# A change to a kernel

A Trainium2 kernel in raw Bass. Each change is traced through the code before it is run; then its result is given, and at the end why.

## The inputs

From the reference program:

~~~python
kernel_name = 'mk_metaformer_d1_conv_nchw512_42a2f5'
~~~

The reference program's inputs, by name, type and shape:

~~~text
x: float32 [16, 512, 32, 32]
L0_conv_w_qkv: float32 [1536, 512]
L0_conv_w_proj: float32 [512, 512]
L0_conv_b_proj: float32 [512]
L0_ffn_fc1_w: float32 [2048, 512]
L0_ffn_fc1_b: float32 [2048]
L0_ffn_fc2_w: float32 [256, 2048]
L0_ffn_fc2_b: float32 [256]
~~~

## The kernel

This version passes the check below. Parts that the changes do not touch are left out, as marked.

~~~python
from contextlib import ExitStack
import concourse.bass as bass
from concourse import mybir
F32 = mybir.dt.float32
F32R = mybir.dt.float32r
F16 = mybir.dt.float16
I32 = mybir.dt.int32
ALU = mybir.AluOpType
ACT = mybir.ActivationFunctionType
AX = mybir.AxisListType
RMAX = bass.bass_isa.ReduceOp.max
P = 128
B = 16
C = 512
J = C // P
N = 1024
H = N // 2
HD = 64
HEADS = C // HD
PAIRS = HEADS // 2
CHUNKS = N // P
HID = 2048
G = HID // P
M2 = C // 2
MT = M2 // P
# ... lines 26 to 29 left out
E_SCALE = 32768.0
# ... lines 31 to 38 left out
    def __init__(self, sem, per, primed=False):
        self.sem, self.per, self.primed = sem, per, primed
    def at(self, b, n):
        return (b + (1 if self.primed else 0)) * self.per + n
def wait(eng, count, b, n):
    eng.wait_ge(count.sem, count.at(b, n))
class Norm:
    def __init__(self, nc, ctx, tag, eps, bank, ones):
        def sb(name, shape, dt=F32):
            return ctx.enter_context(nc.sbuf_tensor(f"{name}_{tag}", shape, dt))
        def cnt(name, per):
            return Count(ctx.enter_context(nc.semaphore(f"{name}_{tag}")), per)
# ... lines 51 to 63 left out
        self.centred = cnt("centred", 2)
# ... lines 65 to 77 left out
    def pool_sum(self, pool, x, b, h):
# ... lines 79 to 83 left out
        self.nc.gpsimd.tensor_tensor(self.pair_sum[:, :, :], x[:, 0:2, t], x[:, 2:4, t],
                                     ALU.add).then_inc(self.x_pair.sem, 1)
        wait(pool, self.x_pair, b, h + 1)
        self.nc.gpsimd.tensor_tensor(self.x_sum[:, h, :], self.pair_sum[:, 0, :], self.pair_sum[:, 1, :],
                                     ALU.add).then_inc(self.x_summed.sem, 1)
    def pe_mean(self, pe, b, h):
        wait(pe, self.x_summed, b, h + 1)
        if h and self.banks == 1:
            wait(pe, self.centred, b, h)
        elif not (isinstance(b, int) and b == 0):
            wait(pe, self.guess_err, b - 1, self.units)
        self.nc.tensor.matmul(self.half_bank(h), self.ones[:, :], self.x_sum[:, h, :], start=True,
                              stop=True).then_inc(self.mean.sem, 1)
    def dve_centre(self, dve, x, out, b, h):
        t = slice(h * H, h * H + H)
        wait(dve, self.mean, b, h + 1)
        self.nc.vector.tensor_tensor(out[:, :, t], x[:, :, t],
                                     self.half_bank(h).unsqueeze(1).broadcast_to((P, J, H)),
                                     ALU.subtract).then_inc(self.centred.sem, 1)
    def act_square(self, act, xc, b, h):
        t = slice(h * H, h * H + H)
        wait(act, self.centred, b, h + 1)
        if h:
            wait(act, self.sq_pair, b, h)
        self.nc.scalar.activation(self.sq[:, :, :], xc[:, :, t], ACT.Square).then_inc(self.squared.sem, 1)
    def pool_sq_sum(self, pool, b, h):
        wait(pool, self.squared, b, h + 1)
        if h:
            wait(pool, self.sq_summed, b, h)
        else:
            wait(pool, self.x_summed, b, 2)
        self.nc.gpsimd.tensor_tensor(self.pair_sum[:, :, :], self.sq[:, 0:2, :], self.sq[:, 2:4, :],
                                     ALU.add).then_inc(self.sq_pair.sem, 1)
        wait(pool, self.sq_pair, b, h + 1)
        self.nc.gpsimd.tensor_tensor(self.sq_sum[:, h, :], self.pair_sum[:, 0, :], self.pair_sum[:, 1, :],
                                     ALU.add).then_inc(self.sq_summed.sem, 1)
    def pe_var(self, pe, b, h):
        wait(pe, self.sq_summed, b, h + 1)
        if self.banks == 2:
            wait(pe, self.centred, b, h + 1)
        elif h:
            wait(pe, self.guess_err, b, h)
        else:
            wait(pe, self.centred, b, 2)
        self.nc.tensor.matmul(self.half_bank(h), self.ones[:, :], self.sq_sum[:, h, :], start=True,
                              stop=True).then_inc(self.var.sem, 1)
    def act_guess(self, act, b, u):
# ... lines 131 to 138 left out
        self.nc.scalar.activation(self.r0[:, :], self.r0[:, :], ACT.Exp,
                                  scale=-0.5).then_inc(self.guessed.sem, 1)
    def dve_newton(self, dve, b, u):
        nc = self.nc
        wait(dve, self.guessed, b, u + 1)
        nc.vector.tensor_tensor(self.m2r[:, :], self.r0[:, :], self.r0[:, :],
                                ALU.mult).then_inc(self.guess_sq.sem, 1)
        wait(dve, self.guess_sq, b, u + 1)
        nc.vector.scalar_tensor_tensor(self.m2r[:, :], self.unit_bank(), self.eps, self.m2r[:, :],
                                       ALU.add, ALU.mult).then_inc(self.guess_err.sem, 1)
        wait(dve, self.guess_err, b, u + 1)
        nc.vector.scalar_tensor_tensor(self.m2r[:, :], self.m2r[:, :], 3.0, self.r0[:, :],
                                       ALU.subtract, ALU.mult).then_inc(self.inv_dev.sem, 1)
def split3(nc, out, a_hi, a_lo, b_hi, b_lo, start, stop, skip=False):
# ... lines 153 to 159 stand in the diff
            return ctx.enter_context(nc.sbuf_tensor(name, shape, dt))
        def sem(name):
            return ctx.enter_context(nc.semaphore(name))
        def cnt(name, per, primed=False):
            return Count(sem(name), per, primed)
        wq_hi = sb("wq_hi", [P, J, 3 * C], F16)
# ... lines 166 to 176 stand in the diff
        ek_hi = sb("ek_hi", [P, PAIRS, N], F32R)
# ... lines 178 to 183 stand in the diff
        vn_lo = sb("vn_lo", [P, 2, C], F16)
        qv_hi = sb("qv_hi", [P, PAIRS, P], F32R)
        qv_lo = sb("qv_lo", [P, PAIRS, P], F32R)
        mt_hi = sb("mt_hi", [P, PAIRS, C], F32R)
        mt_lo = sb("mt_lo", [P, PAIRS, C], F32R)
# ... lines 189 to 194 stand in the diff
        k_bias = sb("k_bias", [P, PAIRS])
        k_sum = sb("k_sum", [P, PAIRS])
        k_inv = sb("k_inv", [P, PAIRS])
        k_gain = sb("k_gain", [P, PAIRS])
# ... lines 199 to 201 left out
        ring = [ctx.enter_context(nc.psum_tensor(f"ring{i}", [P, 2, H], F32)) for i in range(3)]
        qv_bank = ctx.enter_context(nc.psum_tensor("qv_bank", [P, PAIRS, P], F32))
        nbank = ctx.enter_context(nc.psum_tensor("norm_bank", [P, 1, H], F32))
# ... lines 205 to 213 stand in the diff
        xhi = cnt("xn_hi_ready", 2)
        xlo = cnt("xn_lo_ready", 2)
        k_full = cnt("k_full", PAIRS)
        k_maxed = cnt("k_maxed", PAIRS)
        k_biased = cnt("k_biased", PAIRS)
# ... lines 219 to 245 left out
        def batches(eng, body):
            with eng.Fori(0, B // 2 - 1) as i:
                for par in range(2):
                    body(i * 2 + par, par, False)
            for par in range(2):
# ... lines 251 to 264 stand in the diff
                    wait(sp, x1_r, b, 2 * half + 2)
                    sp.dma_start(x1_dram[b][:, j, :], xb[:, par, j, :]).then_inc(x1_stored.sem, 16)
# ... lines 267 to 272 stand in the diff
            nc.gpsimd.memset(ones[:, :], 1.0 / C).then_inc(consts, 1)
            nc.gpsimd.memset(norm.eps_col[:, :], LN_C_EPS).then_inc(consts, 1)
            nc.gpsimd.memset(qv_hi[:, :, :].bitcast(F32), 0.0).then_inc(consts, 1)
# ... lines 276 to 283 stand in the diff
                    norm.pool_sum(pool, xb[:, par, :, :], b, h)
            def xn_low(b, h):
                t = slice(h * H, h * H + H)
                wait(pool, xhi, b, h + 1)
                nc.gpsimd.tensor_tensor(xn_lo[:, :, t], xc[:, :, t], xn_hi[:, :, t],
                                        ALU.subtract).then_inc(xlo.sem, 1)
            def k_low(b, j):
                wait(pool, ek_hi_r, b, j + 1)
                nc.gpsimd.tensor_tensor(ek_lo[:, j, :], e_tmp[:, j % 2, :], ek_hi[:, j, :].bitcast(F32),
                                        ALU.subtract).then_inc(ek_lo_r.sem, 1)
            def v_low(b, t):
                wait(pool, vn_hi_r, b, t + 1)
# ... lines 296 to 301 stand in the diff
                xn_low(0, h)
            def body(b, par, last):
                more = not (last and par)
                k_low(b, 0)
                k_low(b, 1)
                if more:
# ... lines 308 to 315 stand in the diff
                    for h in range(2):
                        xn_low(b + 1, h)
            batches(pool, body)
        @block.scalar
# ... lines 320 to 330 stand in the diff
                if free is not None:
                    wait(act, k_full, free, PAIRS)
                nc.scalar.activation(xn_hi[:, :, t], xc[:, :, t], ACT.Copy).then_inc(xhi.sem, 1)
# ... lines 334 to 344 left out
            def k_high(b, j):
                wait(act, k_exp, b, j + 1)
                wait(act, o_full, b - 1, J)
                nc.scalar.activation(ek_hi[:, j, :], e_tmp[:, j % 2, :], ACT.Copy).then_inc(ek_hi_r.sem, 1)
            def q_high(b, t):
                wait(act, q_shift, b, t + 1)
                nc.scalar.activation(eq[:, t % 2, :], eq[:, t % 2, :], ACT.Exp,
                                     scale=un_scale).then_inc(q_exp.sem, 1)
# ... lines 353 to 356 left out
                    wait(act, qv_used, b, t - 1)
                nc.scalar.activation(eq_hi[:, t % 2, :], eq[:, t % 2, :], ACT.Copy,
                                     scale=E_SCALE).then_inc(eq_hi_r.sem, 1)
# ... lines 360 to 371 stand in the diff
                    k_tile(b, j, j)
                    k_high(b, j)
                for t in range(CHUNKS):
                    if more and t in (6, 7):
                        norm.act_guess(act, b + 1, t - 6)
# ... lines 377 to 384 stand in the diff
                wait(act, qv_used, b, CHUNKS)
                for d in range(2):
                    s = slice(d * HD, d * HD + HD)
                    nc.scalar.activation(qv_hi[s, :, s], qv_bank[s, :, s], ACT.Copy).then_inc(qv_hi_r.sem, 1)
                for p in range(PAIRS):
# ... lines 390 to 396 left out
                    nc.scalar.activation(mt_hi[:, p, :], ring[(12 + p // 2) % 3][:, p % 2, :], ACT.Copy,
                                         scale=k_gain[:, p:p + 1]).then_inc(mt_hi_r.sem, 1)
                if more:
                    for h in range(2):
                        xn_high(b + 1, h, b)
# ... lines 402 to 433 stand in the diff
                elif not (isinstance(b, int) and b == 0):
                    wait(dve, xs, b - 1, 2)
                norm.dve_newton(dve, b, h)
            def x_scale(b, h):
                t = slice(h * H, h * H + H)
                wait(dve, norm.inv_dev, b, h + 1)
                wait(dve, norm.squared, b, h + 1)
                nc.vector.scalar_tensor_tensor(
                    xc[:, :, t], xc[:, :, t], -0.5 * X_SCALE,
                    norm.m2r[:, :].unsqueeze(1).broadcast_to((P, J, H)), ALU.mult, ALU.mult).then_inc(xs.sem, 1)
            def centre(b, par, h):
                if h == 0:
                    wait(dve, xl, b, 16)
                dve_free = b
                norm.dve_centre(dve, xb[:, par, :, :], xc, dve_free, h)
            def k_tile(b, j, s):
                wait(dve, k_full, b, j + 1)
                nc.vector.reduce_max(k_max[:, j:j + 1], ring[s % 3][:, :, :].rearrange("p a n -> p (a n)"),
                                     AX.X).then_inc(k_maxed.sem, 1)
                wait(dve, k_maxed, b, j + 1)
                nc.vector.tensor_scalar(k_bias[:, j:j + 1], k_max[:, j:j + 1], un_scale, -1.0, ALU.mult,
                                        ALU.mult).then_inc(k_biased.sem, 1)
# ... lines 456 to 459 left out
            def q_shift_chunk(b, t):
                bank = ring[(t + 2) % 3][:, 0, :]
                wait(dve, q_full, b, t + 1)
                nc.vector.reduce_max(q_max[:, t % 2, :], heads(bank), AX.X).then_inc(q_maxed.sem, 1)
# ... lines 464 to 466 left out
                nc.vector.tensor_tensor(heads(eq[:, t % 2, :]), heads(bank), spread(q_max[:, t % 2, :]),
                                        ALU.subtract).then_inc(q_shift.sem, 1)
            def v_chunk(b, t):
                bank = ring[(t + 2) % 3][:, 1, :]
                wait(dve, q_exp, b, t + 1)
                nc.vector.reduce_sum(q_sum[:, t % 2, :], heads(eq[:, t % 2, :]), AX.X).then_inc(q_summed.sem, 1)
# ... lines 473 to 480 left out
                nc.vector.scalar_tensor_tensor(heads(vn[:, t % 2, :]), heads(bank), V_SCALE,
                                               spread(q_inv[:, t % 2, :]), ALU.mult,
                                               ALU.mult).then_inc(v_norm.sem, 1)
            def q_low(b, t):
                wait(dve, eq_hi_r, b, t + 1)
# ... lines 486 to 516 stand in the diff
                    nc.vector.tensor_tensor(qv_lo[s, :, s], qv_bank[s, :, s], qv_hi[s, :, s].bitcast(F32),
                                            ALU.subtract).then_inc(qv_lo_r.sem, 1)
                def k_gains(n, js):
# ... lines 520 to 522 left out
                    nc.vector.tensor_scalar(k_gain[:, js], k_inv[:, js], m_scale, None,
                                            ALU.mult).then_inc(k_gained.sem, 1)
                k_gains(1, slice(0, 3))
                k_tile(b, 3, 11)
                for p in range(PAIRS):
                    if p == 3:
                        k_gains(2, slice(3, 4))
                        wait(dve, ek_hi_r, b, PAIRS)
                        nc.vector.tensor_tensor(ek_lo[:, 3, :], e_tmp[:, 1, :], ek_hi[:, 3, :].bitcast(F32),
                                                ALU.subtract).then_inc(ek_last.sem, 1)
# ... lines 533 to 535 left out
                    nc.vector.scalar_tensor_tensor(mt_lo[:, p, :], ring[(12 + p // 2) % 3][:, p % 2, :],
                                                   k_gain[:, p:p + 1], mt_hi[:, p, :].bitcast(F32),
                                                   ALU.mult, ALU.subtract).then_inc(mt_lo_r.sem, 1)
                for j in range(J):
                    wait(dve, o_full, b, j + 1)
                    nc.vector.scalar_tensor_tensor(
                        xb[:, par, j, :], ring[(14 + j) % 3][:, :, :].rearrange("p a n -> p (a n)"),
                        bproj[:, j:j + 1], xb[:, par, j, :], ALU.add, ALU.add).then_inc(x1_r.sem, 1)
            batches(dve, body)
        @block.tensor
        def _(pe):
# ... lines 547 to 553 stand in the diff
                for c in range(J):
                    last = split3(nc, ring[s % 3][:, h, :], wq_hi[:, c, w], wq_lo[:, c, w], xn_hi[:, c, t],
                                  xn_lo[:, c, t], c == 0, c == J - 1)
# ... lines 557 to 575 left out
                last.then_inc(qv_used.sem, 1)
            for h in range(2):
# ... lines 578 to 583 stand in the diff
                wait(pe, x1_r, b - 1, 2)
                for h in range(2):
# ... lines 586 to 591 left out
                for t in range(CHUNKS):
                    if t == 0:
                        wait(pe, x1_r, b - 1, 4)
                    elif t < 3:
                        wait(pe, k_exp, b, t)
                    else:
                        wait(pe, v_norm, b, t - 2)
# ... lines 599 to 606 stand in the diff
                for h in range(2):
                    k = k_half(b, 2, 10, h)
# ... lines 609 to 615 left out
                for p in range(PAIRS):
# ... lines 617 to 620 left out
                    split3(nc, ring[(12 + p // 2) % 3][:, p % 2, :], qv_hi[:, p, :], qv_lo[:, p, :],
                           wp_hi[:, p, :], wp_lo[:, p, :], True, True).then_inc(m_full.sem, 1)
                for j in range(J):
# ... lines 624 to 628 left out
                    for p in range(PAIRS):
# ... lines 630 to 635 left out
                        for h in range(2):
                            t = slice(h * H, h * H + H)
                            last = split3(nc, ring[(14 + j) % 3][:, h, :], mt_hi[:, p, js], mt_lo[:, p, js],
# ... lines 639 to 645 stand in the diff
            return ctx.enter_context(nc.sbuf_tensor(name, shape, dt))
        def sem(name):
            return ctx.enter_context(nc.semaphore(name))
# ... lines 649 to 651 left out
        HB = 4
        w1_hi = sb("w1_hi", [P, MT, HID], F32R)
# ... lines 654 to 663 stand in the diff
        mean = sb("mean_row", [P, 2, N])
        gain = sb("gain", [P, N])
        pairc = sb("pairc", [P, MT, H])
        quad = sb("quad", [P, 2, MT, T2])
# ... lines 668 to 673 left out
        add = sb("add", [P, MT, N])
        interp = add[:, 0, :].rearrange("p (j m) -> p j m", j=J)
        hbank = [ctx.enter_context(nc.psum_tensor(f"hbank{i}", [P, T2], F32)) for i in range(HB)]
        obank = ctx.enter_context(nc.psum_tensor("obank", [P, MT, T2], F32))
# ... lines 678 to 683 stand in the diff
        w1_lo_r = sem("w1_lo_ready")
        w2_hi_r = sem("w2_hi_ready")
        w2_lo_r = sem("w2_lo_ready")
        xl = cnt("f_x_loaded", 16)
        meaned = cnt("mean_kept", 2)
# ... lines 689 to 706 left out
        def batches(eng, body):
# ... lines 708 to 711 left out
                    body(i * 2 + par, par, False, False)
            for par in range(2):
# ... lines 714 to 726 stand in the diff
                    wait(sp, z_r, b, 2 * half + 2)
                    sp.dma_start(out_dram[b][:, j, :], zb[:, par, j, :]).then_inc(z_stored[par].sem, 16)
            def body(b, par, last, first):
                if not (last and par):
                    wait(sp, scaled, b, J)
                    sp.dma_start(xb[:, :, :], x1_dram[b + 1]).then_inc(xl.sem, 16)
                if not first:
                    store(b - 1, 1 - par)
                if last and par:
                    store(b, par)
                    for k in range(2):
                        wait(sp, z_stored[k], b - par, 32)
            batches(sp, body)
        @block.gpsimd
        def _(pool):
# ... lines 742 to 748 stand in the diff
                t = slice(h * H, h * H + H)
                wait(pool, norm.centred, b, h + 1)
                if h:
                    wait(pool, quaded, b, h)
                nc.gpsimd.tensor_tensor(pairc[:, :, :], xb[:, 0:4:2, t], xb[:, 1:4:2, t],
# ... lines 754 to 760 stand in the diff
            def pre(b, par):
                sums(b, par)
                for h in range(2):
                    norm.pool_sq_sum(pool, b, h)
# ... lines 765 to 771 stand in the diff
                    pre(b + 1, 1 - par)
            batches(pool, body)
# ... lines 774 to 783 stand in the diff
            def keep_mean(b, par, h):
                wait(act, norm.centred, b, h + 1)
                nc.scalar.activation(mean[:, par, h * H:h * H + H], nbank[:, h, :], ACT.Copy).then_inc(meaned.sem, 1)
            def ll_high(b, par, free):
                wait(act, quaded, b, 2)
                if free is not None:
                    wait(act, h_full, free, G)
                nc.scalar.activation(ll_hi[:, :, :], quad[:, par, :, :], ACT.Copy,
                                     scale=-0.25).then_inc(ll_hi_r.sem, 1)
            def hidden(b, g):
# ... lines 794 to 796 left out
                else:
                    wait(act, h_lo_r, b - 1, G + g - 1)
# ... lines 799 to 801 left out
                if g >= 4:
                    wait(act, h_used, b, g - 3)
# ... lines 804 to 813 stand in the diff
                for g in range(G):
                    if more and g in MEAN_AT:
# ... lines 816 to 821 left out
                if more:
                    ll_high(b + 1, 1 - par, b)
            batches(act, body)
# ... lines 825 to 842 stand in the diff
                nc.vector.tensor_scalar(gain[:, :], norm.m2r[:, :], -0.5, 1.0, ALU.mult,
                                        ALU.add).then_inc(gained.sem, 1)
            def low_band(b, par, h):
                t = slice(h * H, h * H + H)
                t2 = slice(h * H // 2, h * H // 2 + H // 2)
                wait(dve, norm.inv_dev, b, 1)
                wait(dve, paired, b, h + 1)
                nc.vector.tensor_tensor(pairc[:, :, :], pairc[:, :, :],
                                        norm.m2r[:, t].unsqueeze(1).broadcast_to((P, MT, H)),
                                        ALU.mult).then_inc(pair_normed.sem, 1)
# ... lines 853 to 855 left out
                nc.vector.tensor_tensor(quad[:, par, :, t2], pairc[:, :, 0:H:2], pairc[:, :, 1:H:2],
                                        ALU.add).then_inc(quaded.sem, 1)
            def ll_low(b, par):
                wait(dve, ll_hi_r, b, 1)
                wait(dve, quaded, b, 2)
                nc.vector.scalar_tensor_tensor(ll_lo[:, :, :], quad[:, par, :, :], -0.25,
                                               ll_hi[:, :, :].bitcast(F32), ALU.mult,
                                               ALU.subtract).then_inc(ll_lo_r.sem, 1)
            def hidden_low(b, g):
                wait(dve, h_hi_r, b, g + 1)
                nc.vector.tensor_tensor(h_lo[:, g % 4, :], ht[:, g % 2, :], h_hi[:, g % 4, :].bitcast(F32),
                                        ALU.subtract).then_inc(h_lo_r.sem, 1)
            def result_change(b, par):
                wait(dve, h_used, b, G)
                for m in range(MT):
                    nc.vector.scalar_tensor_tensor(change[:, m, :], quad[:, par, m, :], 0.25,
                                                   obank[:, m, :], ALU.mult,
                                                   ALU.add).then_inc(changed.sem, 1)
                for m in range(MT):
                    wait(dve, changed, b, m + 1)
                    nc.vector.tensor_scalar(change[:, m, :], change[:, m, :], fc2b[:, m:m + 1], 0.5,
                                            ALU.add, ALU.mult).then_inc(halved.sem, 1)
            def result_add(b, par):
                wait(dve, meaned, b, 2)
                for m in range(MT):
                    wait(dve, halved, b, m + 1)
                    nc.vector.tensor_tensor(add[:, m, :].rearrange("p (t s) -> p t s", s=2),
                                            change[:, m, :].unsqueeze(2).broadcast_to((P, T2, 2)),
                                            mean[:, par, :].rearrange("p (t s) -> p t s", s=2),
                                            ALU.add).then_inc(added.sem, 1)
            def result(b, par, j):
                wait(dve, added, b, j // 2 + 1)
# ... lines 888 to 898 stand in the diff
                for g in range(G):
                    if not first and g == 0:
# ... lines 901 to 919 left out
                        result(b, par, j)
            batches(dve, body)
# ... lines 922 to 944 stand in the diff
                gs = slice(g * P, g * P + P)
                for m in range(MT):
                    last = split3(nc, hbank[g % HB][:, :], w1_hi[:, m, gs], w1_lo[:, m, gs], ll_hi[:, m, :],
                                  ll_lo[:, m, :], m == 0, m == MT - 1)
                last.then_inc(h_full.sem, 1)
            def fc2(b, g, first):
                wait(pe, h_lo_r, b, g + 1)
                if g == 0 and not first:
                    wait(pe, changed, b - 1, MT)
# ... lines 954 to 958 left out
            def body(b, par, last, first):
                more = not (last and par)
                wait(pe, ll_lo_r, b, 1)
                for g in range(G):
                    if more and g in MEAN_PE:
                        norm.pe_mean(pe, b + 1, MEAN_PE.index(g))
                    if more and g in VAR_PE:
                        if g == VAR_PE[0]:
                            wait(pe, meaned, b + 1, 2)
# ... lines 968 to 971 left out
                for g in range(G - LAG, G):
                    fc2(b, g, first)
# ... lines 974 to 982 stand in the diff
    from concourse.bass_utils import run_bass_kernel_spmd
    a = {k: np.ascontiguousarray(v) for k, v in inputs.items()}
    pos = np.arange(C, dtype=np.float32) / np.float32(C - 1) * np.float32(M2 - 1)
    at = np.clip(np.floor(pos).astype(np.int32), 0, M2 - 2)
    frac = (pos - at.astype(np.float32)).astype(np.float32)
    interp = np.zeros((C, M2), np.float32)
    interp[np.arange(C), at] = np.float32(1.0) - frac
    interp[np.arange(C), at + 1] = frac
    def tiles(w):
        return np.ascontiguousarray(w.reshape(-1, P, w.shape[1]).transpose(1, 0, 2))
    def by_tile(w, j):
# ... lines 994 to 1001 stand in the diff
        "interp": tiles(by_tile(interp, MT)),
        "fc2_t": tiles(by_tile(np.ascontiguousarray(a["L0_ffn_fc2_w"].T), MT)),
        "fc2_b": a["L0_ffn_fc2_b"].reshape(P, MT),
# ... lines 1005 to 1007 left out
    scratch = nc.dram_tensor("x1_scratch", (B, C, N), F32, kind="Internal").ap()
# ... lines 1009 to 1012 left out
~~~

## The check

Each version is built for the chip and then run in the instruction-level simulator with its race detector on. The run must end, and the outputs must be finite and agree with the reference within bounds. A version can fail by a data race, a semaphore race, a deadlock, NaN or inf, wrong values, a read of memory that it has not written, or a refusal by the build. The simulator fills memory that was never written with NaN and refuses most reads of bytes that still belong to an earlier tile.

## Change 1, to the kernel above

~~~diff
--- before.py
+++ after.py
@@ -153,7 +153,7 @@
     nc.tensor.matmul(out, a_hi, b_hi, start=start, stop=False, skip_group_check=skip)
     nc.tensor.matmul(out, a_hi, b_lo, start=False, stop=False, skip_group_check=skip)
     return nc.tensor.matmul(out, a_lo, b_hi, start=False, stop=stop, skip_group_check=skip)
-def attention(nc, x_dram, wqkv_dram, wproj_dram, bproj_dram, x1_dram):
+def attention(nc, xb, xc, handed, x_dram, wqkv_dram, wproj_dram, bproj_dram, x1_dram, fc1t_dram):
     ctx = ExitStack()
     with ctx:
         def sb(name, shape, dt=F32):
@@ -166,11 +166,6 @@
         wq_lo = sb("wq_lo", [P, J, 3 * C], F16)
         wp_hi = sb("wp_hi", [P, PAIRS, C], F32R)
         wp_lo = sb("wp_lo", [P, PAIRS, C], F32R)
-        xb = sb("xb", [P, 2, J, N])
-        stage = xb[:, :, :, :].rearrange("p a j n -> p (a j n)")
-        wq_st = stage[:, 0:J * 3 * C]
-        wp_st = stage[:, J * 3 * C:J * 3 * C + PAIRS * C]
-        xc = sb("xc", [P, J, N])
         xn_hi = sb("xn_hi", [P, J, N], F16)
         xn_lo = sb("xn_lo", [P, J, N], F16)
         e_tmp = sb("e_tmp", [P, 2, N])
@@ -178,6 +173,9 @@
         ek_lo = sb("ek_lo", [P, PAIRS, N], F32R)
         eq = sb("eq", [P, 2, C])
         vn = sb("vn", [P, 2, C])
+        qk_st = xb[:, 1, :, :]
+        v_st = e_tmp[:, :, :].rearrange("p a n -> p (a n)").rearrange("p (j n) -> p j n", j=J)
+        wp_st = [eq, vn]
         eq_hi = sb("eq_hi", [P, 2, C], F16)
         eq_lo = sb("eq_lo", [P, 2, C], F16)
         vn_hi = sb("vn_hi", [P, 2, C], F16)
@@ -189,6 +187,7 @@
         ones = sb("ones", [P, P])
         bproj = sb("bproj", [P, J])
         small = sb("small", [P, 8])
+        part_max = sb("part_max", [P, 2])
         row_max, all_max, exp_bits = small[:, 0:1], small[:, 1:2], small[:, 2:3]
         w_scale, un_scale, m_scale = small[:, 3:4], small[:, 4:5], small[:, 5:6]
         k_max = sb("k_max", [P, PAIRS])
@@ -205,9 +204,11 @@
         norm = Norm(nc, ctx, "a", LN_C_EPS, nbank, ones)
         w_in = sem("w_in")
         prep = sem("prep")
-        wq_hi_done = sem("wq_hi_done")
-        w_ready = sem("w_ready")
+        wp_in = sem("wp_in")
+        w_hi_done = sem("w_hi_done")
+        w_lo_done = sem("w_lo_done")
         consts = sem("consts")
+        maxed = sem("maxed")
         xl = cnt("x_loaded", 16)
         x1_stored = cnt("x1_stored", 32)
         xs = cnt("x_scaled", 2)
@@ -251,14 +252,15 @@
                 body(B - 2 + par, par, True)
         @block.sync
         def _(sp):
-            sp.dma_start(wq_st, wqkv_dram).then_inc(w_in, 16)
-            sp.dma_start(wp_st, wproj_dram).then_inc(w_in, 16)
-            sp.dma_start(bproj[:, :], bproj_dram).then_inc(w_in, 16)
-            sp.wait_ge(w_ready, 4)
-            for b in range(2):
-                if b:
-                    wait(sp, xl, b - 1, 16)
-                sp.dma_start(xb[:, b, :, :], x_dram[b]).then_inc(xl.sem, 16)
+            sp.dma_start(xb[:, 0, :, :], x_dram[0]).then_inc(xl.sem, 16)
+            sp.dma_start(qk_st, wqkv_dram[:, :, 0:2 * C]).then_inc(w_in, 16)
+            sp.dma_start(v_st, wqkv_dram[:, :, 2 * C:3 * C]).then_inc(w_in, 16)
+            for k in range(2):
+                sp.dma_start(wp_st[k][:, :, :], wproj_dram[:, 2 * k:2 * k + 2, :]).then_inc(wp_in, 16)
+            sp.dma_start(bproj[:, :], bproj_dram).then_inc(wp_in, 16)
+            sp.wait_ge(w_lo_done, 3)
+            wait(sp, xl, 0, 16)
+            sp.dma_start(xb[:, 1, :, :], x_dram[1]).then_inc(xl.sem, 16)
             def body(b, par, last):
                 for half in range(2):
                     j = slice(2 * half, 2 * half + 2)
@@ -267,6 +269,10 @@
                 wait(sp, x1_stored, b, 32)
                 if not last:
                     sp.dma_start(xb[:, par, :, :], x_dram[b + 2]).then_inc(xl.sem, 16)
+                elif par == 0:
+                    sp.dma_start(xb[:, 0, :, :], fc1t_dram[:, :, 0:HID // 2]).then_inc(handed, 16)
+                    wait(sp, xlo, b + 1, 2)
+                    sp.dma_start(xc[:, :, :], x1_dram[0]).then_inc(handed, 16)
             batches(sp, body)
         @block.gpsimd
         def _(pool):
@@ -276,8 +282,6 @@
             nc.gpsimd.memset(qv_lo[:, :, :].bitcast(F32), 0.0).then_inc(consts, 1)
             pool.sem_inc(ek_lo_r.sem, PAIRS - 1)
             pool.sem_inc(vn_lo_r.sem, CHUNKS)
-            pool.wait_ge(prep, 1)
-            nc.gpsimd.partition_all_reduce(all_max, row_max, P, RMAX).then_inc(prep, 1)
             def norm_sums(b, par):
                 wait(pool, xl, b, 16)
                 for h in range(2):
@@ -296,6 +300,8 @@
                 nc.gpsimd.tensor_tensor(vn_lo[:, t % 2, :], vn[:, t % 2, :], vn_hi[:, t % 2, :],
                                         ALU.subtract).then_inc(vn_lo_r.sem, 1)
             norm_sums(0, 0)
+            pool.wait_ge(prep, 1)
+            nc.gpsimd.partition_all_reduce(all_max, row_max, P, RMAX).then_inc(prep, 1)
             for h in range(2):
                 norm.pool_sq_sum(pool, 0, h)
             for h in range(2):
@@ -308,8 +314,8 @@
                     norm_sums(b + 1, 1 - par)
                 for t in range(1, CHUNKS):
                     v_low(b, t - 1)
-                    if more and t in (4, 5):
-                        norm.pool_sq_sum(pool, b + 1, t - 4)
+                    if more and t in (3, 4):
+                        norm.pool_sq_sum(pool, b + 1, t - 3)
                 v_low(b, CHUNKS - 1)
                 k_low(b, 2)
                 if more:
@@ -320,11 +326,9 @@
         def _(act):
             nc.scalar.preload_act_table_set("natural_log_exp_and_others")
             act.wait_ge(consts, 4)
-            act.wait_ge(prep, 5)
-            nc.scalar.activation(wq_hi[:, :, :], wq_st.rearrange("p (j n) -> p j n", j=J), ACT.Copy,
-                                 scale=w_scale).then_inc(wq_hi_done, 1)
-            nc.scalar.activation(wp_hi[:, :, :], wp_st.rearrange("p (j n) -> p j n", j=PAIRS),
-                                 ACT.Copy).then_inc(wq_hi_done, 1)
+            def qkv_high(part, staged):
+                nc.scalar.activation(wq_hi[:, :, part * C:part * C + C], staged, ACT.Copy,
+                                     scale=w_scale).then_inc(w_hi_done, 1)
             def xn_high(b, h, free):
                 t = slice(h * H, h * H + H)
                 wait(act, xs, b, h + 1)
@@ -360,12 +364,19 @@
             def v_high(b, t):
                 wait(act, v_norm, b, t + 1)
                 nc.scalar.activation(vn_hi[:, t % 2, :], vn[:, t % 2, :], ACT.Copy).then_inc(vn_hi_r.sem, 1)
-            for h in range(2):
-                norm.act_square(act, xc, 0, h)
+            norm.act_square(act, xc, 0, 0)
+            act.wait_ge(prep, 6)
+            qkv_high(1, qk_st[:, :, C:2 * C])
+            norm.act_square(act, xc, 0, 1)
+            qkv_high(0, qk_st[:, :, 0:C])
+            qkv_high(2, v_st)
             for h in range(2):
                 norm.act_guess(act, 0, h)
-            for h in range(2):
                 xn_high(0, h, None)
+            act.wait_ge(wp_in, 48)
+            for k in range(2):
+                nc.scalar.activation(wp_hi[:, 2 * k:2 * k + 2, :], wp_st[k][:, :, :],
+                                     ACT.Copy).then_inc(w_hi_done, 1)
             def body(b, par, last):
                 more = not (last and par)
                 for j in range(2):
@@ -377,8 +388,8 @@
                     q_high(b, t)
                     if t:
                         v_high(b, t - 1)
-                    if more and t in (3, 4):
-                        norm.act_square(act, xc, b + 1, t - 3)
+                    if more and t in (2, 3):
+                        norm.act_square(act, xc, b + 1, t - 2)
                 v_high(b, CHUNKS - 1)
                 k_tile(b, 2, 10)
                 k_high(b, 2)
@@ -402,32 +413,41 @@
             batches(act, body)
         @block.vector
         def _(dve):
-            dve.wait_ge(w_in, 48)
-            nc.vector.tensor_reduce(row_max, wq_st, AX.X, ALU.max, apply_absolute_value=True).then_inc(prep, 1)
-            dve.wait_ge(prep, 2)
-            nc.vector.tensor_scalar_max(exp_bits, all_max, 1e-30).then_inc(prep, 1)
-            dve.wait_ge(prep, 3)
-            nc.vector.tensor_scalar(exp_bits.bitcast(I32), exp_bits.bitcast(I32), 0x7F800000, None,
-                                    ALU.bitwise_and).then_inc(prep, 1)
-            dve.wait_ge(prep, 4)
-            nc.vector.tensor_scalar(un_scale.bitcast(I32), exp_bits.bitcast(I32), 1.0, float(-24 * 2 ** 23),
-                                    ALU.mult, ALU.add)
-            nc.vector.tensor_scalar(m_scale.bitcast(I32), exp_bits.bitcast(I32), 1.0, float(-20 * 2 ** 23),
-                                    ALU.mult, ALU.add)
-            nc.vector.tensor_scalar(w_scale.bitcast(I32), exp_bits.bitcast(I32), -1.0, float(268 * 2 ** 23),
-                                    ALU.mult, ALU.add).then_inc(prep, 1)
-            dve.wait_ge(prep, 5)
             dve.sem_inc(x1_r.sem, J)
             dve.sem_inc(ek_last.sem, 1)
             dve.sem_inc(qv_lo_r.sem, 2)
-            dve.wait_ge(wq_hi_done, 1)
-            nc.vector.scalar_tensor_tensor(wq_lo[:, :, :].rearrange("p j n -> p (j n)"), wq_st, w_scale,
-                                           wq_hi[:, :, :].rearrange("p j n -> p (j n)"), ALU.mult,
-                                           ALU.subtract).then_inc(w_ready, 2)
-            dve.wait_ge(wq_hi_done, 2)
-            nc.vector.tensor_tensor(wp_lo[:, :, :].rearrange("p j n -> p (j n)"), wp_st,
-                                    wp_hi[:, :, :].rearrange("p j n -> p (j n)").bitcast(F32),
-                                    ALU.subtract).then_inc(w_ready, 2)
+            def weight_scales():
+                dve.wait_ge(w_in, 32)
+                for k, staged in enumerate((qk_st, v_st)):
+                    nc.vector.tensor_reduce(part_max[:, k:k + 1], staged, AX.XY, ALU.max,
+                                            apply_absolute_value=True).then_inc(maxed, 1)
+                dve.wait_ge(maxed, 2)
+                nc.vector.tensor_reduce(row_max, part_max[:, :], AX.X, ALU.max).then_inc(prep, 1)
+            def weight_scales_after_pool():
+                dve.wait_ge(prep, 2)
+                nc.vector.tensor_scalar_max(exp_bits, all_max, 1e-30).then_inc(prep, 1)
+                dve.wait_ge(prep, 3)
+                nc.vector.tensor_scalar(exp_bits.bitcast(I32), exp_bits.bitcast(I32), 0x7F800000, None,
+                                        ALU.bitwise_and).then_inc(prep, 1)
+                dve.wait_ge(prep, 4)
+                nc.vector.tensor_scalar(un_scale.bitcast(I32), exp_bits.bitcast(I32), 1.0,
+                                        float(-24 * 2 ** 23), ALU.mult, ALU.add)
+                nc.vector.tensor_scalar(m_scale.bitcast(I32), exp_bits.bitcast(I32), 1.0,
+                                        float(-20 * 2 ** 23), ALU.mult, ALU.add).then_inc(prep, 1)
+                nc.vector.tensor_scalar(w_scale.bitcast(I32), exp_bits.bitcast(I32), -1.0,
+                                        float(268 * 2 ** 23), ALU.mult, ALU.add).then_inc(prep, 1)
+                dve.wait_ge(prep, 6)
+            def qkv_low(n, part, staged):
+                dve.wait_ge(w_hi_done, n)
+                w = slice(part * C, part * C + C)
+                nc.vector.scalar_tensor_tensor(wq_lo[:, :, w], staged, w_scale, wq_hi[:, :, w], ALU.mult,
+                                               ALU.subtract).then_inc(w_lo_done, 1)
+            def projection_low():
+                for k in range(2):
+                    p = slice(2 * k, 2 * k + 2)
+                    dve.wait_ge(w_hi_done, 4 + k)
+                    nc.vector.tensor_tensor(wp_lo[:, p, :], wp_st[k][:, :, :], wp_hi[:, p, :].bitcast(F32),
+                                            ALU.subtract).then_inc(w_lo_done, 1)
             def newton(b, h):
                 if h:
                     wait(dve, xs, b, h)
@@ -486,31 +506,39 @@
                 nc.vector.scalar_tensor_tensor(eq_lo[:, t % 2, :], eq[:, t % 2, :], E_SCALE,
                                                eq_hi[:, t % 2, :], ALU.mult,
                                                ALU.subtract).then_inc(eq_lo_r.sem, 1)
-            for h in range(2):
-                centre(0, 0, h)
+            centre(0, 0, 0)
+            weight_scales()
+            centre(0, 0, 1)
+            weight_scales_after_pool()
+            qkv_low(1, 1, qk_st[:, :, C:2 * C])
+            qkv_low(2, 0, qk_st[:, :, 0:C])
+            qkv_low(3, 2, v_st)
             for h in range(2):
                 newton(0, h)
                 x_scale(0, h)
+            projection_low()
             def body(b, par, last):
                 more = not (last and par)
                 k_tile(b, 0, 0)
                 k_tile(b, 1, 1)
                 for t in range(CHUNKS):
-                    if more and t in (3, 4):
-                        if t == 3:
+                    if more and t in (2, 3):
+                        if t == 2:
                             wait(dve, xlo, b, 2)
-                        centre(b + 1, 1 - par, t - 3)
+                        centre(b + 1, 1 - par, t - 2)
                     q_shift_chunk(b, t)
                     if more and t in (6, 7):
                         newton(b + 1, t - 6)
                     if t:
                         v_chunk(b, t - 1)
                         q_low(b, t - 1)
-                    if more and t in (6, 7):
-                        x_scale(b + 1, t - 6)
+                    if more and t == 6:
+                        x_scale(b + 1, 0)
                 v_chunk(b, CHUNKS - 1)
                 q_low(b, CHUNKS - 1)
                 k_tile(b, 2, 10)
+                if more:
+                    x_scale(b + 1, 1)
                 for d in range(2):
                     s = slice(d * HD, d * HD + HD)
                     wait(dve, qv_hi_r, b, 2)
@@ -547,7 +575,6 @@
             pe.sem_inc(o_full.sem, J)
             pe.sem_inc(qv_used.sem, CHUNKS)
             pe.wait_ge(consts, 4)
-            pe.wait_ge(w_ready, 4)
             def k_half(b, j, s, h):
                 t = slice(h * H, h * H + H)
                 w = slice(C + j * P, C + j * P + P)
@@ -578,6 +605,7 @@
                 norm.pe_mean(pe, 0, h)
             for h in range(2):
                 norm.pe_var(pe, 0, h)
+            pe.wait_ge(w_lo_done, 5)
             def body(b, par, last):
                 more = not (last and par)
                 wait(pe, xlo, b, 2)
@@ -599,8 +627,8 @@
                     chunk(b, t)
                     if t >= 2:
                         qv_chunk(b, t - 2)
-                    if more and t in (2, 3):
-                        norm.pe_mean(pe, b + 1, t - 2)
+                    if more and t in (1, 2):
+                        norm.pe_mean(pe, b + 1, t - 1)
                     if more and t in (5, 6):
                         norm.pe_var(pe, b + 1, t - 5)
                 wait(pe, v_norm, b, 6)
@@ -639,7 +667,7 @@
                                           ek_hi[:, p, t], ek_lo[:, p, t], p == 0, p == PAIRS - 1)
                     last.then_inc(o_full.sem, 1)
             batches(pe, body)
-def feed_forward(nc, x1_dram, fc1t_dram, fc1b_dram, interp_dram, fc2t_dram, fc2b_dram, out_dram):
+def feed_forward(nc, zb, xb, handed, x1_dram, fc1t_dram, fc1b_dram, interp_dram, fc2t_dram, fc2b_dram, out_dram):
     ctx = ExitStack()
     with ctx:
         def sb(name, shape, dt=F32):
@@ -654,10 +682,8 @@
         w1_lo = sb("w1_lo", [P, MT, HID], F32R)
         w2_hi = sb("w2_hi", [P, G, M2], F32R)
         w2_lo = sb("w2_lo", [P, G, M2], F32R)
-        xb = sb("fx", [P, J, N])
-        zb = sb("zb", [P, 2, J, N])
-        w1_st = zb[:, :, :, :].rearrange("p a j n -> p (a j n)").rearrange("p (j n) -> p j n", j=J)
-        w2_st = xb[:, :, :].rearrange("p j n -> p (j n)").rearrange("p (g m) -> p g m", g=G)
+        w1_st = [zb[:, k, :, :] for k in range(2)]
+        w2_st = zb[:, 0, :, :].rearrange("p j n -> p (j n)").rearrange("p (g m) -> p g m", g=G)
         ones = sb("f_ones", [P, P])
         fc1b = sb("fc1b", [P, G])
         fc2b = sb("fc2b", [P, MT])
@@ -678,6 +704,8 @@
         nbank = ctx.enter_context(nc.psum_tensor("f_norm_bank", [P, 2, H], F32))
         norm = Norm(nc, ctx, "b", LN_T_EPS, nbank, ones)
         w_in = sem("f_w_in")
+        w1b_in = sem("w1b_in")
+        w2_in = sem("w2_in")
         consts = sem("f_consts")
         w1_full = sem("w1_full")
         w1_hi_r = sem("w1_hi_ready")
@@ -714,13 +742,12 @@
                 body(B - 2 + par, par, True, False)
         @block.sync
         def _(sp):
-            sp.dma_start(w1_st, fc1t_dram).then_inc(w_in, 16)
             sp.dma_start(interp[:, :, :], interp_dram).then_inc(w_in, 16)
-            sp.dma_start(w2_st, fc2t_dram).then_inc(w_in, 16)
             sp.dma_start(fc1b[:, :], fc1b_dram).then_inc(w_in, 16)
             sp.dma_start(fc2b[:, :], fc2b_dram).then_inc(w_in, 16)
-            sp.wait_ge(w2_lo_r, 1)
-            sp.dma_start(xb[:, :, :], x1_dram[0]).then_inc(xl.sem, 16)
+            sp.dma_start(w1_st[1], fc1t_dram[:, :, HID // 2:HID]).then_inc(w1b_in, 16)
+            sp.wait_ge(w1_full, 4)
+            sp.dma_start(w2_st, fc2t_dram).then_inc(w2_in, 16)
             def store(b, par):
                 for half in range(2):
                     j = slice(2 * half, 2 * half + 2)
@@ -742,7 +769,10 @@
             nc.gpsimd.memset(ones[:, :], 1.0 / C).then_inc(consts, 1)
             nc.gpsimd.memset(norm.eps_col[:, :], LN_T_EPS).then_inc(consts, 1)
             def sums(b, par):
-                wait(pool, xl, b, 16)
+                if isinstance(b, int) and b == 0:
+                    pool.wait_ge(handed, 32)
+                else:
+                    wait(pool, xl, b - 1, 16)
                 for h in range(2):
                     norm.pool_sum(pool, xb, b, h)
             def pair(b, par, h):
@@ -754,7 +784,9 @@
                                         ALU.add).then_inc(paired.sem, 1)
             def gains(b, par, j):
                 wait(pool, gained, b, 1)
-                if not (isinstance(b, int) and b < 2):
+                if isinstance(b, int) and b < 2:
+                    pool.wait_ge(w2_lo_r, 1)
+                else:
                     wait(pool, z_stored[par], b - par - 2, 32)
                 nc.gpsimd.tensor_tensor(zb[:, par, j, :], xb[:, j, :], gain[:, :],
                                         ALU.mult).then_inc(scaled.sem, 1)
@@ -765,7 +797,6 @@
                     pair(b, par, h)
                 for j in range(J):
                     gains(b, par, j)
-            pool.wait_ge(w1_full, MT * 4)
             pre(0, 0)
             def body(b, par, last, first):
                 if not (last and par):
@@ -774,10 +805,8 @@
         @block.scalar
         def _(act):
             act.wait_ge(consts, 2)
-            act.wait_ge(w_in, 80)
-            nc.scalar.activation(w2_hi[:, :, :], w2_st, ACT.Copy).then_inc(w2_hi_r, 1)
-            for i in range(MT * 4):
-                m, n = i // 4, i % 4
+            def fc1_high(i):
+                n, m = i // MT, i % MT
                 act.wait_ge(w1_full, i + 1)
                 nc.scalar.activation(w1_hi[:, m, n * H:n * H + H], hbank[i % HB][:, :],
                                      ACT.Copy).then_inc(w1_hi_r, 1)
@@ -804,10 +833,18 @@
                 else:
                     wait(act, h_used, b - 1, G + g - 3)
                 nc.scalar.activation(h_hi[:, g % 4, :], ht[:, g % 2, :], ACT.Copy).then_inc(h_hi_r.sem, 1)
+            fc1_high(0)
             for h in range(2):
                 keep_mean(0, 0, h)
                 norm.act_square(act, xb, 0, h)
+                fc1_high(1 + h)
+            for i in range(3, 6):
+                fc1_high(i)
             norm.act_guess(act, 0, 0)
+            fc1_high(6)
+            act.wait_ge(w2_in, 16)
+            nc.scalar.activation(w2_hi[:, :, :], w2_st, ACT.Copy).then_inc(w2_hi_r, 1)
+            fc1_high(7)
             ll_high(0, 0, None)
             def body(b, par, last, first):
                 more = not (last and par)
@@ -825,18 +862,13 @@
         @block.vector
         def _(dve):
             dve.sem_inc(h_lo_r.sem, G)
-            dve.wait_ge(w2_hi_r, 1)
-            nc.vector.tensor_tensor(w2_lo[:, :, :], w2_st, w2_hi[:, :, :].bitcast(F32),
-                                    ALU.subtract).then_inc(w2_lo_r, 1)
-            for i in range(MT * 4):
-                m, n = i // 4, i % 4
+            def fc1_low(i):
+                n, m = i // MT, i % MT
                 dve.wait_ge(w1_hi_r, i + 1)
                 nc.vector.tensor_tensor(w1_lo[:, m, n * H:n * H + H], hbank[i % HB][:, :],
                                         w1_hi[:, m, n * H:n * H + H].bitcast(F32),
                                         ALU.subtract).then_inc(w1_lo_r, 1)
             def centre(b, par, h):
-                if h == 0:
-                    wait(dve, xl, b, 16)
                 wait(dve, norm.x_pair, b, h + 1)
                 norm.dve_centre(dve, xb, xb, b, h)
             def gain_row(b):
@@ -888,11 +920,20 @@
                 wait(dve, scaled, b, j + 1)
                 nc.vector.tensor_tensor(zb[:, par, j, :], zb[:, par, j, :], add[:, j // 2, :],
                                         ALU.add).then_inc(z_r.sem, 1)
+            fc1_low(0)
             for h in range(2):
                 centre(0, 0, h)
+                fc1_low(1 + h)
+            for i in range(3, 6):
+                fc1_low(i)
             norm.dve_newton(dve, 0, 0)
             for h in range(2):
                 low_band(0, 0, h)
+            fc1_low(6)
+            dve.wait_ge(w2_hi_r, 1)
+            nc.vector.tensor_tensor(w2_lo[:, :, :], w2_st, w2_hi[:, :, :].bitcast(F32),
+                                    ALU.subtract).then_inc(w2_lo_r, 1)
+            fc1_low(7)
             ll_low(0, 0)
             def body(b, par, last, first):
                 more = not (last and par)
@@ -922,23 +963,28 @@
         @block.tensor
         def _(pe):
             pe.sem_inc(h_used.sem, G)
-            pe.wait_ge(w_in, 80)
             pe.wait_ge(consts, 2)
+            pe.wait_ge(handed, 32)
+            pe.wait_ge(w_in, 48)
             for i in range(MT * 4):
-                m, n = i // 4, i % 4
+                n, m = i // MT, i % MT
+                if i == 4:
+                    pe.wait_ge(w1b_in, 16)
                 if i >= HB:
                     pe.wait_ge(w1_lo_r, i - HB + 1)
                 for c in range(J):
                     last = nc.tensor.matmul(hbank[i % HB][:, :], interp[:, c, m * P:m * P + P],
-                                            w1_st[:, c, n * H:n * H + H], start=c == 0, stop=c == J - 1)
+                                            w1_st[n // 2][:, c, n % 2 * H:n % 2 * H + H], start=c == 0,
+                                            stop=c == J - 1)
                 last.then_inc(w1_full, 1)
+                if i in (1, 2):
+                    norm.pe_mean(pe, 0, i - 1)
+                if i == 4:
+                    wait(pe, meaned, 0, 2)
+                if i in (4, 5):
+                    norm.pe_var(pe, 0, i - 4)
             pe.wait_ge(w1_lo_r, MT * 4)
             pe.wait_ge(w2_lo_r, 1)
-            for h in range(2):
-                norm.pe_mean(pe, 0, h)
-            wait(pe, meaned, 0, 2)
-            for h in range(2):
-                norm.pe_var(pe, 0, h)
             def fc1(b, g):
                 if g >= HB:
                     wait(pe, h_act, b, g - HB + 1)
@@ -974,9 +1020,15 @@
             batches(pe, body)
 def program(nc, x, wqkv_t, wproj_t, bproj, fc1_t, fc1_b, interp, fc2_t, fc2_b, scratch, out):
     by_batch = "b (p j) n -> b p j n"
-    attention(nc, x.rearrange(by_batch, j=J), wqkv_t, wproj_t, bproj, scratch.rearrange(by_batch, j=J))
-    feed_forward(nc, scratch.rearrange(by_batch, j=J), fc1_t, fc1_b, interp, fc2_t, fc2_b,
-                 out.rearrange(by_batch, j=J))
+    x1 = scratch.rearrange(by_batch, j=J)
+    with (
+        nc.sbuf_tensor("tokens", [P, 2, J, N], F32) as two,
+        nc.sbuf_tensor("centred", [P, J, N], F32) as one,
+        nc.semaphore("handed") as handed,
+    ):
+        attention(nc, two, one, handed, x.rearrange(by_batch, j=J), wqkv_t, wproj_t, bproj, x1, fc1_t)
+        feed_forward(nc, two, one, handed, x1, fc1_t, fc1_b, interp, fc2_t, fc2_b,
+                     out.rearrange(by_batch, j=J))
 def kernel(**inputs):
     import numpy as np
     import concourse.bacc as bacc
@@ -994,8 +1046,8 @@
         return np.ascontiguousarray(w.reshape(w.shape[0], P, j).transpose(0, 2, 1).reshape(w.shape[0], -1))
     arrays = {
         "x": a["x"].reshape(B, C, N),
-        "wqkv_t": np.ascontiguousarray(a["L0_conv_w_qkv"].T).reshape(P, J * 3 * C),
-        "wproj_t": tiles(by_tile(np.ascontiguousarray(a["L0_conv_w_proj"].T), J)).reshape(P, PAIRS * C),
+        "wqkv_t": np.ascontiguousarray(a["L0_conv_w_qkv"].T).reshape(P, J, 3 * C),
+        "wproj_t": tiles(by_tile(np.ascontiguousarray(a["L0_conv_w_proj"].T), J)),
         "bproj": a["L0_conv_b_proj"].reshape(P, J),
         "fc1_t": tiles(np.ascontiguousarray(a["L0_ffn_fc1_w"].T)),
         "fc1_b": np.ascontiguousarray(a["L0_ffn_fc1_b"].reshape(G, P).T),
~~~

### Trace

1. Hunks in order.
 - `attention` receives `xb`, `xc`, `handed` and `fc1t_dram`. Staging moves to `xb[:, 1]` (`qk_st`), `e_tmp` (`v_st`) and `eq`/`vn` (`wp_st`).
 - `part_max` and the semaphores `wp_in`, `w_hi_done`, `w_lo_done`, `maxed` are new.
 - The SP prologue is reordered. In its last even batch SP loads half of fc1 into `xb[:, 0]` and x1 batch 0 into `xc`, both on `handed`.
 - Pool moves the all-reduce after `norm_sums(0, 0)`, and the square sums go to t = 3, 4.
 - ACT and DVE split the weight preparation. Centring and squaring move to t = 2, 3, `pe_mean` to t = 1, 2, and `x_scale(b + 1, 1)` goes after `k_tile(b, 2, 10)`.
 - `feed_forward` takes the shared tensors, splits the fc1 staging, and interleaves the fc1 tiles with batch 0's norm. `program` allocates the shared memory.

2. Shapes. `qk_st` is [128, 4, 1024], equal to `wqkv_dram[:, :, 0:2 * C]`. `v_st` views 2048 elements as [4, 512], equal to the third part. `eq` and `vn` are [2, 512] and take `wproj_dram[:, 2k:2k+2, :]` of [128, 4, 512]. The host arrays are reshaped to 3-D with the same row order p*4+j. Each view matches its source.

3. Space. Attention in bytes: wq 24576, wp 16384, shared tensors 49152, xn 16384, `e_tmp` 8192, ek 32768, eq/vn 8192, their halves 8192, qv 4096, mt 16384, ones 512 give 184832. `Norm` is partly hidden; its uses suggest about 24576, hence about 209408 plus a few hundred for the columns. The Trainium skill's SBUF page leaves about 208 KiB after the descriptor scratch. The two large tensors only moved outward, and the new buffer is 8 bytes. In `feed_forward`, 16384 and 32768 are replaced by the same shared bytes. Room remains on these figures.

4. Weight scales. Is `prep` still exact? DVE row max gives 1, Pool all-reduce 2, then 3, 4, `m_scale` 5, `w_scale` 6. ACT waits 6 and DVE waits 6. `un_scale` has no increment, but it precedes two increments on DVE, whose queue is strict FIFO, and its first readers come after DVE's own `wait_ge(prep, 6)` or ACT's wait. `part_max` is written twice with `maxed` reaching 2 before the next reduce reads it. `w_in` has two DMAs and DVE waits 32, the full count. Nothing is open here.

5. Prologue cycle? DVE `centre(0, 0, 0)` needs mean 1, which needs `x_summed` 1 from Pool's first work. `weight_scales` needs only DMAs and gives Pool its prep 1. `centre(0, 0, 1)` needs mean 2; PE waits centred 1, already made. ACT squares half 0, waits prep 6, does `qkv_high(1, ...)`, then `act_square` h=1 waits `sq_pair` 1, made by Pool after the all-reduce. The DVE chain after Pool needs only prep 2. Then `qkv_low(1..3)` follow `w_hi_done` 1..3. PE var 0 needs centred 2, var 1 needs `guess_err` 1 from `newton(0, 0)`. ACT runs guess 0, `xn_high` 0 (xs 1), guess 1, `xn_high` 1; DVE runs newton 0, scale 0, newton 1, scale 1. They alternate without a cycle, and `projection_low` follows at `w_hi_done` 4 and 5. PE gets `w_lo_done` 5.

6. Staging lifetimes. `sp.wait_ge(w_lo_done, 3)` guards `xb[:, 1]` before x[1] loads. The three increments follow ACT's reads through `w_hi_done`, and the reduces precede them on DVE. `e_tmp` is rewritten by ACT's key exponentials after `k_biased`, hence after `k_full`, hence after PE's `w_lo_done` 5. `eq` and `vn` are next written by DVE after `projection_low`, and ACT's reads of them ended before `w_hi_done` 5. `bproj` is covered by ACT's `wp_in` 48, relayed by `w_hi_done`.

7. Steady loop, b to b+1. Could Pool and ACT now lock? Pool at t=3 runs `v_low(b, 2)`, needing `vn_hi_r` 3 from ACT's `v_high(b, 2)` at t=3. That call stands before `act_square(b + 1, 1)`, which waits for `sq_pair` 1, made after `v_low(b, 2)`. No lock. `squared` 1 comes from ACT t=2. DVE centre 0 at t=2 needs mean 1 from PE t=1; PE t=2 `pe_mean` 1 needs centred 1; DVE t=3 centre 1 needs that mean. `qv_chunk(b, 0)`, ahead of PE's second mean, is fed by visible work of DVE, ACT and Pool t=1.

8. Is `xc` free at t=2? `wait(dve, xlo, b, 2)` moved along to `if t == 2`, so Pool's reads are done; ACT's reads precede `xhi`. The late `x_scale(b + 1, 1)` uses `m2r` from newton at t=7, and no newton intervenes. Its consumer `xn_high(b + 1, 1)` is at the end of ACT's body. Newton at t=7 waits xs 1 from t=6.

9. Hand-over at b=14. `wait(sp, x1_stored, b, 32)` precedes the fc1 load into `xb[:, 0]`, and batch 15 uses parity 1. `xlo` for batch 15 is 15*2+2 = 32, reached in Pool's body 14, so SP is not waiting on its own later work. All `xc` readers precede that count. `x1_dram[0]` was confirmed stored long before. `handed` collects 32 and is only waited at 32, as the DMA page's warning on shared semaphores requires.

10. `feed_forward` tiles. i = 0..3 give n = 0, 1, all from `w1_st[0]`; i = 4..7 use `w1_st[1]` after `w1b_in` 16. `zb[:, 1]` was stored before SP left attention. The w2 load into `zb[:, 0]` waits `w1_full` 4. `w_in` now counts 48 and PE waits 48; ACT and DVE inherit it through `w1_full`. Tile i reuses `hbank[i % 4]` after `w1_lo_r` i-3, and DVE's read follows ACT's through `w1_hi_r`, so no bank is shared in time.

11. `feed_forward` order. PE: 0, 1, mean 0, 2, mean 1, 3, tile 4, `meaned` 2, var 0, tile 5, var 1, 6, 7. ACT reaches `meaned` 2 before tile 2 and needs only tiles 0, 1 for it. DVE centre 1 precedes low 2. Tile 6 needs `w1_lo_r` 3 and tile 7 needs 4, both before newton on DVE. ACT's guess needs the variances and tile 5, available. `low_band` pairs with Pool through `paired`/`quaded`. Then w2 needs ACT's `w2_in`. Everything advances.

12. `zb` overwritten early? `gains` for b=0 waits `w2_lo_r`, after w2's last reader. For b=1 it writes `zb[:, 1]`, still possibly read by tile 7 when `w2_lo_r` rises. But Pool's batch 1 `sums` waits `xl`, whose load waits `scaled` of batch 0 and so `gained`. The call of `gain_row` is hidden; for b=1 `gains` also waits that batch's own `gained`, which DVE raises in its body, after `fc1_low(7)`. Tile 7 is then complete before `zb[:, 1]` is written.

13. `xl` shift. The first load here is batch 1 and gives 16; `wait(pool, xl, b - 1, 16)` at b=1 is 16, at b=15 it is 240. The removed DVE wait is covered by `x_pair` and `mean`, both behind Pool's wait.

14. Weighing. No fault is found. The riskiest access is the load of `xc` with x1 batch 0 while attention still runs, closed by `wait(sp, xlo, b + 1, 2)`. Next is w2 over fc1's half, closed by `sp.wait_ge(w1_full, 4)`. The forecast is that the version passes.

Verdict before the run: it passes the check (chance of passing: 84 in 100).

### Result

The version passed the check.

## Why change 1 passed

A near version deadlocked:

~~~text
DeadlockException: Deadlock detected!
simulate(): machine quiescent with 33 timeline(s) still parked — deadlock:
  core 0 I-1194: parked on SemWait { wait: SyncWait { sync_type: semaphore, id: 136, ant_name: Some("q_exp"), wait_mode: sem_ge_reg, wait_value: None, wait_reg: Some("DVE_tmp_1167") }, receive_overhead_ns: 7 }
  core 0 I-2237: parked on SemWait { wait: SyncWait { sync_type: semaphore, id: 143, ant_name: Some("vn_lo_ready"), wait_mode: sem_ge_reg, wait_value: None, wait_reg: Some("PE_tmp_2234") }, receive_overhead_ns: 29 }
  core 0 I-236: parked on SemWait { wait: SyncWait { sync_type: semaphore, id: 142, ant_name: Some("vn_hi_ready"), wait
~~~

From that version to this one:

~~~diff
--- before.py
+++ after.py
@@ -315,6 +315,6 @@
                 for t in range(1, CHUNKS):
                     v_low(b, t - 1)
-                    if more and t in (4, 5):
-                        norm.pool_sq_sum(pool, b + 1, t - 4)
+                    if more and t in (3, 4):
+                        norm.pool_sq_sum(pool, b + 1, t - 3)
                 v_low(b, CHUNKS - 1)
                 k_low(b, 2)
~~~

The riskiest place is the handshake between ACT and Pool over batch b+1's squares inside batch b's chunk loop. ACT's `norm.act_square(act, xc, b + 1, t - 2)` for half 1 runs at t=3 and waits for `sq_pair` 1. Pool raises that in `norm.pool_sq_sum(pool, b + 1, t - 3)`, now at t=3, after `v_low(b, 2)`. That call needs `vn_hi_r` 3, from ACT's `v_high(b, 2)`, which stands before the square at t=3. So the chain closes.

In the near version Pool had `if more and t in (4, 5):`. The first square sum then came after `v_low(b, 3)`, needing `vn_hi_r` 4 from `v_high(b, 3)`, which ACT reaches only at t=4, behind the square at t=3 that waits for Pool. Each waits for the other.

The message names waits on `vn_hi_ready`, `vn_lo_ready` and `q_exp`. These are likely Pool in `v_low`, PE starved of `vn_lo`, and DVE wanting chunk 4's exponential. The printed part does not show ACT's wait.

Before the change ACT squared at t in (3, 4) and Pool summed at (4, 5), so `v_high(b, 3)` preceded the second square. The rule is from the code: each queue issues its waits in program order.

The trace in hindsight. The forecast was right. Step 7 decided it: `vn_hi_r` 3 comes from `v_high(b, 2)`, ahead of the square waiting for `sq_pair` 1. Step 2 has a false sentence. Step 2 says "The host arrays are reshaped to 3-D with the same row order p*4+j". That holds for `wqkv_t`, but `wproj_t` comes from `tiles`, whose entry [p, k] is row k*128+p, and its reshape was removed; its layout is still unchanged. Step 11's "needs only tiles 0, 1 for it" holds for ACT's own queue alone: `keep_mean` for half 1 waits for `centred` 2, hence for the second mean, which PE issues after tile 2; tile 2 waits for no copy-out, so the order still advances. Step 3's `Norm` total and step 12's place for `gain_row` rest on left-out lines, as does the content of `qv_chunk` in step 7. The pass shows that the space fits and that the simulator found no race in step 12's place; what a chip does was not run.

To carry over. When the per-chunk slot of one engine's work is moved in a software-pipelined loop, rerun the cross-engine waits at the new slot: the increment a queue blocks on must not depend on work later in that same queue.
